# Stage C: uneven step sizes, constant loads moved to the scalar queue, and reordered tensor, scalar and vector work

A Trainium2 kernel in raw Bass, reviewed for correctness before it was run.

## The reference

~~~python
import numpy as np
import jax
import jax.numpy as jnp
def _softmax(x, axis=-1):
    return jax.nn.softmax(x, axis=axis)
def _gelu(x):
    return jax.nn.gelu(x, approximate=True)
def _silu(x):
    return jax.nn.silu(x)
def _sigmoid(x):
    return jax.nn.sigmoid(x)
def _layernorm(x, axis=-1, eps=1e-5):
    m = jnp.mean(x, axis=axis, keepdims=True)
    v = jnp.var(x, axis=axis, keepdims=True)
    return (x - m) / jnp.sqrt(v + eps)
def _scatter_add(tgt, idx, src, axis=0):
    return tgt.at[idx].add(src)
def _segment_sum(src, seg, n):
    return jax.ops.segment_sum(src, seg, n)
kernel_name = 'mk_metaformer_d1_conv_nchw256_0f2dba'
def setup_inputs(seed: int = 0):
    np.random.seed(seed)
    _w = jnp.asarray
    def _rec_inputs():
        import jax
        import jax.numpy as jnp
        _gk = jax.random.key(seed)
        x = -0.0009896 + 1 * jax.random.normal(jax.random.fold_in(_gk, 1), (2, 256, 56, 56), jnp.float32)
        return x
    x = _rec_inputs()
    def _L0_conv_setup():
        import jax, jax.numpy as jnp
        import numpy as np
        K = 7
        NH = 8
        def _window_start(L, k):
            i = jnp.arange(L)
            return jnp.clip(i - k // 2, 0, L - k)
        key = jax.random.key(seed)
        ks = jax.random.split(key, 5)
        B, C, H, W = (2, 256, 56, 56)
        return {'x': jax.random.normal(ks[0], (B, C, H, W), dtype=jnp.float32), 'w_qkv': jax.random.normal(ks[1], (3 * C, C), dtype=jnp.float32) * 0.02, 'b_qkv': jnp.zeros((3 * C,), dtype=jnp.float32), 'rpb': jax.random.normal(ks[2], (NH, 2 * K - 1, 2 * K - 1), dtype=jnp.float32) * 0.02, 'w_proj': jax.random.normal(ks[3], (C, C), dtype=jnp.float32) * 0.02, 'b_proj': jnp.zeros((C,), dtype=jnp.float32)}
    _L0_conv_all = _L0_conv_setup()
    _L0_conv_in = {k: v for k, v in _L0_conv_all.items() if k in ('w_qkv', 'b_qkv', 'rpb', 'w_proj', 'b_proj', )}
    del _L0_conv_all
    def _L0_ffn_setup():
        import jax, jax.numpy as jnp
        import numpy as np
        TOP_K = 2
        key = jax.random.key(seed)
        ks = jax.random.split(key, 4)
        B, L, D, H, E = (8, 4096, 256, 1024, 8)
        s = 0.02
        return {'x': jax.random.normal(ks[0], (B, L, D), jnp.float32), 'Wg': jax.random.normal(ks[1], (D, E), jnp.float32) * s, 'bg': jnp.zeros((E,), jnp.float32), 'W1': jax.random.normal(ks[2], (E, D, H), jnp.float32) * s, 'b1': jnp.zeros((E, H), jnp.float32), 'W2': jax.random.normal(ks[3], (E, H, D), jnp.float32) * s, 'b2': jnp.zeros((E, D), jnp.float32)}
    _L0_ffn_all = _L0_ffn_setup()
    _L0_ffn_in = {k: v for k, v in _L0_ffn_all.items() if k in ('Wg', 'bg', 'W1', 'b1', 'W2', 'b2', )}
    del _L0_ffn_all
    return {
        "x": x,
        "L0_conv_w_qkv": _L0_conv_in["w_qkv"],
        "L0_conv_b_qkv": _L0_conv_in["b_qkv"],
        "L0_conv_rpb": _L0_conv_in["rpb"],
        "L0_conv_w_proj": _L0_conv_in["w_proj"],
        "L0_conv_b_proj": _L0_conv_in["b_proj"],
        "L0_ffn_Wg": _L0_ffn_in["Wg"],
        "L0_ffn_bg": _L0_ffn_in["bg"],
        "L0_ffn_W1": _L0_ffn_in["W1"],
        "L0_ffn_b1": _L0_ffn_in["b1"],
        "L0_ffn_W2": _L0_ffn_in["W2"],
        "L0_ffn_b2": _L0_ffn_in["b2"],
    }
def reference(x, L0_conv_w_qkv, L0_conv_b_qkv, L0_conv_rpb, L0_conv_w_proj, L0_conv_b_proj, L0_ffn_Wg, L0_ffn_bg, L0_ffn_W1, L0_ffn_b1, L0_ffn_W2, L0_ffn_b2):
    import jax
    import jax.numpy as jnp
    def _L0_conv_ref(x, w_qkv, b_qkv, rpb, w_proj, b_proj):
        import jax, jax.numpy as jnp
        import numpy as np
        K = 7
        NH = 8
        def _window_start(L, k):
            i = jnp.arange(L)
            return jnp.clip(i - k // 2, 0, L - k)
        B, C, H, W = x.shape
        d = C // NH
        scale = d ** (-0.5)
        xh = jnp.transpose(x, (0, 2, 3, 1))
        qkv = xh @ w_qkv.T + b_qkv
        qkv = qkv.reshape(B, H, W, 3, NH, d).transpose(3, 0, 4, 1, 2, 5)
        q = qkv[0] * scale
        k = qkv[1]
        v = qkv[2]
        sh = _window_start(H, K)
        sw = _window_start(W, K)
        ri = sh[:, None] + jnp.arange(K)[None, :]
        ci = sw[:, None] + jnp.arange(K)[None, :]
        kw = k[:, :, ri[:, :, None, None], ci[None, None, :, :], :]
        vw = v[:, :, ri[:, :, None, None], ci[None, None, :, :], :]
        attn = jnp.einsum('bnhwd,bnhiwjd->bnhwij', q, kw)
        bih = ri - jnp.arange(H)[:, None] + (K - 1)
        biw = ci - jnp.arange(W)[:, None] + (K - 1)
        bias = rpb[:, bih[:, :, None, None], biw[None, None, :, :]]
        bias = bias.transpose(0, 1, 3, 2, 4)
        attn = attn + bias[None]
        a = jax.nn.softmax(attn.reshape(B, NH, H, W, K * K), axis=-1)
        a = a.reshape(B, NH, H, W, K, K)
        out = jnp.einsum('bnhwij,bnhiwjd->bnhwd', a, vw)
        out = out.transpose(0, 2, 3, 1, 4).reshape(B, H, W, C)
        out = out @ w_proj.T + b_proj
        return jnp.transpose(out, (0, 3, 1, 2))
    def _L0_ffn_ref(x, Wg, bg, W1, b1, W2, b2):
        import jax, jax.numpy as jnp
        import numpy as np
        TOP_K = 2
        B, L, D = x.shape
        E = W1.shape[0]
        xf = x.reshape(-1, D)
        gate_logits = xf @ Wg + bg
        top_w, top_i = jax.lax.top_k(gate_logits, TOP_K)
        top_w = jax.nn.softmax(top_w, axis=-1)
        w_dense = jnp.sum(jax.nn.one_hot(top_i, E, dtype=xf.dtype) * top_w[..., None], axis=1)
        out = jnp.zeros_like(xf)
        for e in range(E):
            h = jax.nn.gelu(xf @ W1[e] + b1[e], approximate=False)
            out = out + w_dense[:, e:e + 1] * (h @ W2[e] + b2[e])
        return out.reshape(B, L, D)
    def _gn(v, G=32, eps=1e-5):
        B_, C_, H_, W_ = v.shape
        g = v.reshape(B_, G, C_ // G, H_, W_)
        m = jnp.mean(g, axis=(2, 3, 4), keepdims=True)
        s = jnp.var(g, axis=(2, 3, 4), keepdims=True)
        return ((g - m) / jnp.sqrt(s + eps)).reshape(v.shape)
    def _ln_c(v, eps=1e-6):
        m = jnp.mean(v, axis=1, keepdims=True)
        s = jnp.var(v, axis=1, keepdims=True)
        return (v - m) / jnp.sqrt(s + eps)
    def _ln_t(v, eps=1e-5):
        m = jnp.mean(v, axis=-1, keepdims=True)
        s = jnp.var(v, axis=-1, keepdims=True)
        return (v - m) / jnp.sqrt(s + eps)
    def _to_tokens(v):
        B_, C_, H_, W_ = v.shape
        return v.reshape(B_, C_, H_ * W_).transpose(0, 2, 1)
    def _from_tokens(t, like):
        B_, C_, H_, W_ = like.shape
        return t.transpose(0, 2, 1).reshape(B_, C_, H_, W_)
    x = x + _L0_conv_ref(_ln_c(x), L0_conv_w_qkv, L0_conv_b_qkv, L0_conv_rpb, L0_conv_w_proj, L0_conv_b_proj)
    t = _to_tokens(x)
    t = t + _L0_ffn_ref(_ln_t(t), L0_ffn_Wg, L0_ffn_bg, L0_ffn_W1, L0_ffn_b1, L0_ffn_W2, L0_ffn_b2)
    x = _from_tokens(t, x)
    return x
_drawn_inputs = setup_inputs
def setup_inputs(seed=0):
    import zlib
    import numpy as np
    out = dict(_drawn_inputs(seed))
    spreads = {'L0_conv_b_qkv': (0.0, 0.1),
     'L0_conv_b_proj': (0.0, 0.1),
     'L0_ffn_bg': (0.0, 0.1),
     'L0_ffn_b1': (0.0, 0.307),
     'L0_ffn_b2': (0.0, 0.1)}
    factors = {'L0_conv_w_qkv': 3.096, 'L0_conv_rpb': 28.237}
    for name, (base, spread) in spreads.items():
        noise = np.random.default_rng([zlib.crc32(name.encode()), seed]).standard_normal(out[name].shape)
        drawn = base * np.exp(spread * noise) if base else spread * noise
        out[name] = jnp.asarray(drawn.astype(out[name].dtype))
    for name, factor in factors.items():
        out[name] = (out[name] * factor).astype(out[name].dtype)
    return out
~~~

## The kernel before

This version passed the check below.

Parts that the change does not touch are left out, as marked.

~~~python
import math
import concourse.bass as bass
from concourse import mybir
from contextlib import ExitStack
F32 = mybir.dt.float32
F16 = mybir.dt.float16
BF16 = mybir.dt.bfloat16
I32 = mybir.dt.int32
U32 = mybir.dt.uint32
ALU = mybir.AluOpType
ACT = mybir.ActivationFunctionType
AX = mybir.AxisListType
B, C, H, W = 2, 256, 56, 56
TOKENS = B * H * W
KC = C // 128
NH, HD, WIN = 8, 32, 7
HALF = WIN // 2
QR, QC = 8, 8
TQ = QR * QC
QT = 112
HP = NH // 2
VW = 4 * HD + 2
VROW = HP * VW
KR, KCOL = QR + WIN - 1, QC + WIN - 1
KEYS = KR * KCOL
BANDS = H // QR
COLS = W // QC
BAND = QR * W
GROUPS = TOKENS // BAND
TPG = BAND // QT
TILES = TOKENS // QT
KC_ROWS = KR // 2
CK = KC_ROWS * KCOL
MODC = 24
NEG = -30000.0
BIAS_R, BIAS_C = KR + HALF * 2, KCOL + HALF * 2
PAD_R, PAD_C = BIAS_R + QR - 1, BIAS_C + QC - 1
RPB = 2 * WIN - 1
E, FH = 8, 1024
HC = FH // 128
ST = 256
CHOICES = 2 * TOKENS
NT = (CHOICES + E * (ST - 1)) // ST
SLOTS = NT * ST
CAP = TOKENS + ST
SPARE = 8 * ST
ROWS = E * CAP + SPARE
TAIL = C
ROW = TAIL + 1 + 2 * E
GPS, XS_RING = 4, 4
STEPS_C = (TOKENS // 128 + GPS - 1) // GPS
LAST_G = TOKENS // 128 - GPS * (STEPS_C - 1)
WSCALE = 64.0
EW = KC * FH
WCH = EW // 2
MAXT = (TOKENS + ST - 1) // ST
def row_offset(r):
    return 0 if r == 0 else (-2 * HALF if r == BANDS - 1 else -HALF)
def key_col(t):
    return min(max(QC * t - HALF, 0), W - KCOL)
def split_on_act(act, w_in, hi):
    act.activation(hi, w_in, ACT.Copy, scale=WSCALE)
    return act.activation(w_in, w_in, ACT.Copy, scale=WSCALE)
def stage_a(nc, x, wqkv, bqk, bv, rpb, w1, ident, rpb_pad, rpb_cols, qk_hi, qk_lo, v_rows, bias, w1s):
    with ExitStack() as c:
        def sb(name, shape, dt):
            return c.enter_context(nc.sbuf_tensor(name, shape, dt))
        def sem(name):
            return c.enter_context(nc.semaphore(name))
# ... lines 70 to 90 left out
        ps_t = c.enter_context(nc.psum_tensor("a_ps_t", [128, KC, 512], F32))
        ps_q = c.enter_context(nc.psum_tensor("a_ps_q", [128, 4, 512], F32))
        ps_v = c.enter_context(nc.psum_tensor("a_ps_v", [128, 2, 512], F32))
        consts = sem("a_consts")
        ident_in = sem("a_ident_in")
        scaled = sem("a_scaled")
# ... lines 97 to 124 left out
        def by_row(t2):
            return t2.rearrange("p (r t w) -> p r t w", r=QR, t=COLS)
        def by_tile(buf, s, m):
            return buf[:, s, m, :].rearrange("p (r w t) -> p r t w", r=QR, t=COLS) if m < 2 else by_row(buf[:, s, m, :])
        def w1_part(n, e, s):
            return w1s[:, bass.ds(e, 1), n, s * WCH:(s + 1) * WCH].rearrange("p a n -> p (a n)")
        with nc.Block() as block:
            @block.sync
            def _(sp):
# ... lines 134 to 153 left out
                load(0, 0)
                sp.dma_start(id_a[:, :], ident).then_inc(ident_in, 16)
                sp.dma_start(w_f[:, :, :], wqkv).then_inc(consts, 16)
                sp.dma_start(b_qk[:, :], bqk).then_inc(consts, 16)
                sp.dma_start(b_v[:, :], bv.to_broadcast([QT, C])).then_inc(consts, 16)
                load(1, BAND)
                for s in range(2):
# ... lines 161 to 180 left out
            def _(dve):
# ... lines 182 to 210 left out
                def step(s, last):
# ... lines 212 to 238 left out
                    for t in range(0, TPG, 2):
                        dve.wait_ge(v_ok, t // 2 + 1)
                        add = dve.tensor_tensor(v_f[:, s, t:t + 2, :],
                                                ps_v[0:QT, t // 2, :].rearrange("p (t c) -> p t c", t=2),
                                                b_v[:, :].rearrange("p (a c) -> p a c", a=1).to_broadcast([QT, 2, C]),
                                                ALU.add)
                        add.then_inc(vf_ok if t else v_read, 1)
                    dve.sem_inc(v_ok, -2)
                normalise(0)
                dve.wait_ge(consts, 48)
                dve.tensor_scalar(w_f[:, :, 0:C], w_f[:, :, 0:C], HD ** -0.5, None, ALU.mult).then_inc(scaled, 1)
                dve.tensor_scalar(b_qk[:, 0:2], b_qk[:, 0:2], HD ** -0.5, None, ALU.mult).then_inc(b_ok, 1)
# ... lines 251 to 389 left out
def stage_b(nc, qk_hi, qk_lo, v_rows, bias, q_mask, k_mask, ident16, attn):
    with ExitStack() as c:
        def sb(name, shape, dt):
            return c.enter_context(nc.sbuf_tensor(name, shape, dt))
        def sem(name):
            return c.enter_context(nc.semaphore(name))
        K2 = 2 * KEYS
        LANES = 2 * TQ
        PVW = 2 * HD + 2
# ... lines 399 to 410 left out
        ps_s = c.enter_context(nc.psum_tensor("b_ps_s", [128, 4, 512], F32))
        ps_p = c.enter_context(nc.psum_tensor("b_ps_p", [128, 2, 1024], F16))
        ps_o = c.enter_context(nc.psum_tensor("b_ps_o", [128, 2, 512], F32))
# ... lines 414 to 436 left out
        TP = 2 * COLS
        SPT = HP // 2
        SPS = COLS * SPT
        STEPS = TP * SPT
        CAST_LAG, READ_LAG, T_LAG, EVAC_LAG, V_LAG = 1, 4, 4, 4, 6
        NORM_LAG, FREE_LAG, STORE_LAG = 8, 9, 10
# ... lines 443 to 446 left out
        with nc.Block() as block:
# ... lines 448 to 589 left out
            def _(dve):
# ... lines 591 to 603 left out
                def pair(off, first, last):
# ... lines 605 to 617 left out
                    def normalise(n):
# ... lines 619 to 621 left out
                        for h in range(2):
                            lanes = slice(h * TQ, (h + 1) * TQ)
                            done = dve.tensor_tensor(
                                o_sb[lanes, n % COLS], heads(n)[lanes, :, h * HD:(h + 1) * HD],
                                inv[lanes, n % 2, :].rearrange("p (a b) -> p a b", b=1).to_broadcast([TQ, HP, HD]),
                                ALU.mult)
                        done.then_inc(scaled, 1)
                    def release():
# ... lines 630 to 632 left out
                        dve.sem_inc(o_free, 1)
                    for k in range(STEPS + (FREE_LAG + 1 if last else 0)):
                        if k < STEPS:
                            bias_and_max(k, 0, off)
# ... lines 637 to 657 left out
            def _(act):
# ... lines 659 to 670 left out
                def pair(r, first, last):
                    used = 0
                    for k in range(STEPS + (STORE_LAG + 1 if last else 0)):
                        if k < STEPS:
                            for u in range(2):
                                exponential(k, u)
                        n = tile_of(earlier(k, STORE_LAG, first))
                        if n is not None:
                            store(r if k >= STORE_LAG else r - 1, n)
                        ev = earlier(k, EVAC_LAG, first)
                        if ev is not None and ev < STEPS:
                            used += 1
                            act.wait_ge(t_ok, used)
                            act.copy(pt_sb[:, ev % 4, :, :].rearrange("p m q -> p (m q)").bitcast(I32),
                                     ps_p[0:CK, ev % 2, :].bitcast(I32)).then_inc(pt_ok, 1)
                    act.sem_inc(m_ok, -2 * STEPS)
                    act.sem_inc(t_ok, -used)
# ... lines 688 to 692 left out
            def _(pool):
                pool.memset(q_st2[:, :, :, :, :].rearrange("p s a h n -> p (s a h n)").bitcast(F32), 0.0).then_inc(q_clear, 1)
                def pair(first, last):
                    used = 0
                    for k in range(STEPS + (CAST_LAG if last else 0)):
                        j = earlier(k, CAST_LAG, first)
                        if j is not None and j < STEPS:
# ... lines 700 to 708 left out
def stage_c(nc, x, attn, wproj, bproj, wg, bg, ident, w2, consts, tri, tok_no, tiles, b1, b2, ident16, x1_out, slots_dram,
            spare, carry, w2s, keep):
    with ExitStack() as c:
        def sb(name, shape, dt):
            return c.enter_context(nc.sbuf_tensor(name, shape, dt))
        def sem(name):
            return c.enter_context(nc.semaphore(name))
        id_c = sb("c_ident", [128, 128], F32)
        w_p = sb("c_w_p", [128, KC, C], F32)
        w_g = sb("c_w_g", [128, KC, E], F32)
        b_f = sb("c_b_f", [128, C], F32)
        b_part = sb("c_b_part", [128, C], BF16)
        b_rows = sb("c_b_rows", [128, C], BF16)
        even = sb("c_even", [128, 128], BF16)
        b_g = sb("c_b_g", [128, E], F32)
        eps = sb("c_eps", [128, 1], F32)
        cf = sb("c_consts", [128, C_CONSTS], F32)
        tri_sb = sb("c_tri", [128, 2, 128], BF16)
        tok_sb = sb("c_tok", [128, STEPS_C * GPS], I32)
        a_sb = sb("c_a", [128, 2, GPS, C], F32)
        x_sb = sb("c_x", [128, 2, GPS, C], F32)
        x1 = sb("c_x1", [128, 2, GPS, C], F32)
        xn = sb("c_xn", [128, 2, GPS, C], F32)
        xs = sb("c_xs", [128, XS_RING, GPS, ROW], I32)
        at = sb("c_at", [128, KC, GPS * 128], F32)
        xt = sb("c_xt", [128, KC, GPS * 128], F32)
        st6 = sb("c_st6", [128, GPS, 6], F32)
        st2 = sb("c_st2", [128, 2, GPS, 2], F32)
        sd = sb("c_sd", [128, 2, GPS], F32)
        rs = sb("c_rs", [128, 2, GPS], F32)
        shift = sb("c_shift", [128, 2, GPS], F32)
        top_i = sb("c_top_i", [128, GPS, 8], U32)
        hot = sb("c_hot", [128, 2, 2 * GPS + 1, E], BF16)
        pos = sb("c_pos", [128, 2 * GPS, E], F32)
        row_f = sb("c_row_f", [128, 2 * GPS], F32)
        slot = sb("c_slot", [128, XS_RING, 2 * GPS], I32)
        w_in = sb("c_w_in", [128, 2, WCH], F32)
        tc = sb("c_tiles", [1, T_CONSTS], F32)
# ... lines 747 to 755 left out
        start = sb("c_start", [1, NT], F32)
        pad_no = sb("c_pad_no", [1, E], I32)
        expert_f = sb("c_expert_f", [1, NT], F32)
        ps_a = c.enter_context(nc.psum_tensor("c_ps_a", [128, KC, 512], F32))
        ps_p = c.enter_context(nc.psum_tensor("c_ps_p", [128, 2, 512], F32))
        ps_x = c.enter_context(nc.psum_tensor("c_ps_x", [128, KC, 512], F32))
        ps_g = c.enter_context(nc.psum_tensor("c_ps_g", [128, 512], F32))
        ps_r = c.enter_context(nc.psum_tensor("c_ps_r", [128, 512], F32))
        iota = cf[:, 0:E]
        base = cf[:, E:2 * E]
        xs16 = xs[:, :, :, :].bitcast(F16)
        xs_f = xs[:, :, :, :].bitcast(F32)
        at_expert = tc[0:1, 0:E + 1]
        tile_no = tc[0:1, E + 1:E + 1 + NT]
        full_at = tc[0:1, E + 1 + NT:E + 1 + NT + MAXT]
        w_ld = sem("c_w_ld")
        b_ld = sem("c_b_ld")
        k_in = sem("c_k_in")
        keep_in = sem("c_keep_in")
        spare_in = sem("c_spare_in")
        ready = sem("c_ready")
        a_in = [sem(f"c_a_in{i}") for i in range(2)]
        x_in = [sem(f"c_x_in{i}") for i in range(2)]
        a_tr = sem("c_a_tr")
        at_ok = sem("c_at_ok")
        p_ok = sem("c_p_ok")
        add_ok = sem("c_add_ok")
# ... lines 783 to 795 left out
        row_ok = sem("c_row_ok")
        st_x1 = [sem(f"c_st_x1{i}") for i in range(2)]
        sent = [sem(f"c_sent{i}") for i in range(XS_RING)]
        w2_ld = [sem(f"c_w2_ld{i}") for i in range(2)]
        w2_hi = sem("c_w2_hi")
        w2_free = sem("c_w2_free")
        pad_ok = sem("c_pad_ok")
        pad_in = sem("c_pad_in")
        def groups(i):
            return GPS if i < STEPS_C - 1 else LAST_G
        def rows(t, i):
            n = groups(i)
            return t[i * GPS * 128:(i * GPS + n) * 128, :].rearrange("(g p) c -> p g c", p=128)
        def sent_before(i):
            return 16 * sum(2 * groups(j) for j in range(i % XS_RING, i, XS_RING))
        def w2_part(n, p):
            e, s = p // 2, p % 2
            return w2s[:, e, n, s * WCH:(s + 1) * WCH]
        parts = [list(range(2 * i, 2 * i + 2)) if i < 3 else [i + 3] for i in range(STEPS_C)]
        with nc.Block() as block:
            @block.sync
            def _(sp):
                def load_a(i):
                    sp.dma_start(a_sb[:, i % 2, 0:groups(i)], rows(attn, i)).then_inc(a_in[i % 2], 16)
                def load_x(i):
                    sp.dma_start(x_sb[:, i % 2, 0:groups(i)], rows(x, i)).then_inc(x_in[i % 2], 16)
                def load_w2(p):
                    sp.dma_start(w_in[:, p % 2], w2[:, p // 2, (p % 2) * WCH:(p % 2 + 1) * WCH]).then_inc(w2_ld[p % 2], 16)
                load_a(0)
                for dst, src in ((id_c[:, :], ident), (w_p[:, :, :], wproj), (w_g[:, :, :], wg)):
                    sp.dma_start(dst, src).then_inc(w_ld, 16)
                sp.dma_start(b_f[:, :], bproj.to_broadcast([128, C])).then_inc(b_ld, 16)
                load_x(0)
                load_a(1)
                load_x(1)
                sp.dma_start(b_g[:, :], bg.to_broadcast([128, E])).then_inc(k_in, 16)
                sp.dma_start(cf[:, :], consts).then_inc(k_in, 16)
                sp.dma_start(tok_sb[:, :], tok_no).then_inc(k_in, 16)
                sp.dma_start(tri_sb[:, :, :], tri).then_inc(k_in, 16)
                sp.dma_start(tc[:, :], tiles).then_inc(k_in, 16)
                for p in range(2):
                    load_w2(p)
                for i in range(2):
                    sp.wait_ge(a_tr, i + 1)
                    load_a(i + 2)
                for i in range(STEPS_C):
                    sp.wait_ge(add_ok, i + 1)
                    sp.dma_start(rows(x1_out, i), x1[:, i % 2, 0:groups(i)]).then_inc(st_x1[i % 2], 16)
                    if i + 2 < STEPS_C:
                        load_x(i + 2)
                    if i + 4 < STEPS_C:
                        sp.wait_ge(a_tr, i + 3)
                        load_a(i + 4)
                    for p in parts[i]:
                        if p + 2 < 2 * E:
                            sp.wait_ge(w2_free, p + 1)
                            load_w2(p + 2)
                    if i == 1:
                        sp.dma_start(keep["id"][:, :], ident16).then_inc(keep_in, 16)
                        sp.dma_start(keep["b1"][:, :], b1).then_inc(keep_in, 16)
                        sp.dma_start(keep["b2"][:, :, :].rearrange("p e c -> p (e c)"), b2.to_broadcast([128, E * C])
                                     ).then_inc(keep_in, 16)
                        sp.dma_start(x1_out[TOKENS:TOKENS + ST, :], x[0:ST, :]).then_inc(spare_in, 16)
                    if 2 <= i < 2 + SPARE // ST:
                        n = E * CAP + (i - 2) * ST
# ... lines 861 to 865 left out
                for s in range(2):
                    sp.wait_ge(st_x1[s], 16 * ((STEPS_C + 1 - s) // 2))
                sp.wait_ge(keep_in, 48)
                sp.wait_ge(spare_in, 16 * (SPARE // ST + 1))
                sp.wait_ge(pad_in, 16 * E)
            @block.tensor
            def _(pe):
                def turn(dst, src, n, done):
                    for k in range(KC):
                        for g in range(n):
                            last = pe.transpose(dst[:, k, g * 128:(g + 1) * 128], src[:, g, k * 128:(k + 1) * 128], id_c[:, :])
                    last.then_inc(done, 1)
                def turn_attention(i):
                    pe.wait_ge(a_in[i % 2], 16 * (i // 2 + 1))
                    if i:
                        pe.wait_ge(at_ok, i)
                    turn(ps_a, a_sb[:, i % 2], groups(i), a_tr)
                def project(i):
                    pe.wait_ge(at_ok, i + 1)
                    if i:
                        pe.wait_ge(add_ok, i)
                    for g in range(groups(i)):
                        out = ps_p[:, g // 2, (g % 2) * C:(g % 2 + 1) * C]
                        pe.matmul(out, even[:, :], b_rows[:, :], start=True, stop=False)
                        for k in range(KC):
                            last = pe.matmul(out, at[:, k, g * 128:(g + 1) * 128], w_p[:, k, :], start=False, stop=k == KC - 1)
                    last.then_inc(p_ok, 1)
                def turn_xn(i):
                    pe.wait_ge(xn_ok, i + 1)
                    if i:
                        pe.wait_ge(xt_ok, i)
                    turn(ps_x, xn[:, i % 2], groups(i), x_tr)
                def rank(i):
                    pe.wait_ge(hot_ok, i + 1)
                    if i:
                        pe.wait_ge(pos_ok, i)
                    n = 2 * groups(i)
                    pe.matmul(ps_r[:, 0:(n + 1) * E], tri_sb[:, 0, :],
                              hot[:, i % 2, 0:n + 1].rearrange("p b e -> p (b e)"), start=True, stop=False)
                    for b in range(1, n + 1):
                        last = pe.matmul(ps_r[:, b * E:(n + 1) * E], tri_sb[:, 1, :],
                                         hot[:, i % 2, 0:n + 1 - b, :].rearrange("p b e -> p (b e)"),
                                         start=False, stop=b == n)
                    last.then_inc(rank_ok, 1)
                def gate_logits(i):
                    pe.wait_ge(xt_ok, i + 1)
                    if i:
                        pe.wait_ge(hot_ok, i)
                    for g in range(groups(i)):
                        for k in range(KC):
                            last = pe.matmul(ps_g[:, g * E:(g + 1) * E], xt[:, k, g * 128:(g + 1) * 128], w_g[:, k, :],
                                             start=k == 0, stop=k == KC - 1)
                    last.then_inc(g_ok, 1)
                pe.wait_ge(w_ld, 48)
                turn_attention(0)
                pe.wait_ge(ready, 1)
                project(0)
                turn_attention(1)
                pe.wait_ge(k_in, 80)
                for i in range(STEPS_C):
                    if i + 1 < STEPS_C:
                        project(i + 1)
                    if i + 2 < STEPS_C:
                        turn_attention(i + 2)
                    turn_xn(i)
                    if i:
                        rank(i - 1)
                    gate_logits(i)
                rank(STEPS_C - 1)
            @block.scalar
            def _(act):
                act.wait_ge(ready, 1)
                def take_attention(i):
                    act.wait_ge(a_tr, i + 1)
                    n = groups(i) * 128
                    act.copy(at[:, :, 0:n], ps_a[:, :, 0:n]).then_inc(at_ok, 1)
                def roots(i):
                    act.wait_ge(var_ok, i + 1)
                    n = groups(i)
                    act.activation(sd[:, i % 2, 0:n], st2[:, i % 2, 0:n, 1], ACT.Sqrt, bias=eps[:, :]).then_inc(sd_ok, 1)
                def normalise(i):
                    act.wait_ge(ab_ok, i + 1)
                    if i >= 2:
                        act.wait_ge(lo_ok, i - 1)
                    for g in range(groups(i)):
                        last = act.activation(xn[:, i % 2, g, :], x1[:, i % 2, g, :], ACT.Identity,
                                              bias=shift[:, i % 2, g:g + 1], scale=rs[:, i % 2, g:g + 1])
                    last.then_inc(xn_ok, 1)
                def high_half(i):
                    n = groups(i)
                    if i >= XS_RING:
                        act.wait_ge(sent[i % XS_RING], sent_before(i))
                    act.wait_ge(xn_ok, i + 1)
                    act.copy(xs16[:, i % XS_RING, 0:n, 0:C], xn[:, i % 2, 0:n]).then_inc(hi_ok, 1)
                def take_xn(i):
                    act.wait_ge(x_tr, i + 1)
                    n = groups(i) * 128
                    act.copy(xt[:, :, 0:n], ps_x[:, :, 0:n]).then_inc(xt_ok, 1)
                def high_w2(p):
                    act.wait_ge(w2_ld[p % 2], 16 * (p // 2 + 1))
                    act.activation(w2_part(0, p), w_in[:, p % 2], ACT.Copy, scale=WSCALE).then_inc(w2_hi, 1)
                take_attention(0)
                take_attention(1)
                for i in range(STEPS_C):
                    roots(i)
                    high_w2(parts[i][0])
                    normalise(i)
                    if i + 2 < STEPS_C:
                        take_attention(i + 2)
                    high_half(i)
                    take_xn(i)
                    for p in parts[i][1:]:
                        high_w2(p)
                act.wait_ge(pad_ok, 1)
                for e in range(E // 2, E):
                    row = act.value_load(pad_no[0:1, e:e + 1], min_val=0, max_val=ROWS - ST)
                    act.dma_start(slots_dram[bass.ds(row, ST), :], spare).then_inc(pad_in, 16)
            @block.gpsimd
            def _(pool):
                def send(i):
                    pool.wait_ge(lo_ok, i + 1)
                    pool.wait_ge(row_ok, i + 1)
                    s = i % XS_RING
                    for b in range(2 * groups(i)):
                        pool.indirect_dma_start(out=slots_dram, out_offset=bass.IndirectOffsetOnAxis(
                            ap=slot[:, s, b:b + 1], axis=0), in_=xs[:, s, b // 2, :], in_offset=None).then_inc(sent[s], 16)
                for i in range(STEPS_C):
                    send(i)
                for s in range(XS_RING):
                    pool.wait_ge(sent[s], sent_before(STEPS_C + (s - STEPS_C) % XS_RING))
            @block.vector
            def _(dve):
                count = [0]
                def link(ins):
                    ins.then_inc(own, 1)
                    count[0] += 1
                    dve.wait_ge(own, count[0])
                def bias_rows():
                    dve.wait_ge(b_ld, 16)
                    dve.memset(b_rows[96:128, :], 0.0)
                    dve.memset(even[:, :], 1.0 / 32)
                    dve.memset(eps[:, :], 1e-5)
                    dve.memset(hot[:, :, :, :].rearrange("p s b e -> p (s b e)").bitcast(F32), 0.0)
                    for n in range(3):
                        link(dve.tensor_copy(b_part[:, :], b_f[:, :]))
                        dve.tensor_copy(b_rows[32 * n:32 * n + 32, :], b_part[32 * n:32 * n + 32, :])
                        if n < 2:
                            link(dve.tensor_tensor(b_f[:, :], b_f[:, :], b_part[:, :], ALU.subtract))
                    dve.wait_ge(k_in, 80)
                    dve.tensor_copy(carry[:, :], base).then_inc(ready, 1)
                def residual(i):
                    s, n = i % 2, groups(i)
                    dve.wait_ge(x_in[s], 16 * (i // 2 + 1))
                    if i >= 2:
                        dve.wait_ge(st_x1[s], 16 * (i // 2))
                        dve.wait_ge(xn_ok, i - 1)
                    dve.wait_ge(p_ok, i + 1)
                    if n == GPS:
                        dve.tensor_tensor(x1[:, s].rearrange("p (b g) c -> p b (g c)", b=2), ps_p[:, :, :],
                                          x_sb[:, s].rearrange("p (b g) c -> p b (g c)", b=2), ALU.add).then_inc(add_ok, 1)
                    else:
                        dve.tensor_tensor(x1[:, s, 0, :], ps_p[:, 0, 0:C], x_sb[:, s, 0, :], ALU.add).then_inc(add_ok, 1)
                    dve.wait_ge(add_ok, i + 1)
                    for g in range(n):
                        last = dve.bn_stats(st6[:, g, :], x1[:, s, g, :])
                    link(last)
                    for g in range(n):
                        last = dve.bn_aggr(st2[:, s, g, :], st6[:, g, :])
                    last.then_inc(var_ok, 1)
                def scales(i):
                    s, n = i % 2, groups(i)
                    dve.wait_ge(sd_ok, i + 1)
                    link(dve.reciprocal(rs[:, s, 0:n], sd[:, s, 0:n]))
                    dve.scalar_tensor_tensor(shift[:, s, 0:n], st2[:, s, 0:n, 0], -1.0, rs[:, s, 0:n], ALU.mult, ALU.mult
                                             ).then_inc(ab_ok, 1)
                def choose(i):
                    r, s, n = i % XS_RING, i % 2, groups(i)
                    dve.wait_ge(g_ok, i + 1)
                    if i >= XS_RING:
                        dve.wait_ge(sent[r], sent_before(i))
                    lg, top = xs_f[:, r, 0:n, TAIL + 1:TAIL + 1 + E], xs_f[:, r, 0:n, TAIL + 1 + E:ROW]
                    if n < GPS:
                        dve.memset(hot[:, s, 2 * n, :], 0.0)
                    link(dve.tensor_tensor(lg, ps_g[:, 0:n * E].rearrange("p (g e) -> p g e", g=n),
                                           b_g[:, :].rearrange("p (a e) -> p a e", a=1).to_broadcast([128, n, E]), ALU.add))
                    for g in range(n):
                        last = dve.max(top[:, g, :], lg[:, g, :])
                    link(last)
                    for g in range(n):
                        last = dve.max_index(top_i[:, g, :], top[:, g, :], lg[:, g, :])
                    link(last)
                    dve.tensor_tensor(hot[:, s, 0:2 * n, :].rearrange("p (g k) e -> p g k e", k=2),
                                      iota.rearrange("p (a b e) -> p a b e", a=1, b=1).to_broadcast([128, n, 2, E]),
                                      top_i[:, 0:n, 0:2].rearrange("p g (k a) -> p g k a", a=1).to_broadcast([128, n, 2, E]),
                                      ALU.is_equal).then_inc(hot_ok, 1)
                def place(i):
                    r, s, n = i % XS_RING, i % 2, 2 * groups(i)
                    dve.wait_ge(rank_ok, i + 1)
                    dve.tensor_tensor(pos[:, 0:n, :], ps_r[:, 0:n * E].rearrange("p (b e) -> p b e", e=E),
                                      carry[:, :].rearrange("p (a e) -> p a e", a=1).to_broadcast([128, n, E]), ALU.add)
                    link(dve.tensor_copy(xs[:, r, 0:n // 2, TAIL], tok_sb[:, i * GPS:i * GPS + n // 2]))
                    dve.tensor_tensor(carry[:, :], ps_r[:, n * E:(n + 1) * E], carry[:, :], ALU.add).then_inc(pos_ok, 1)
                    link(dve.tensor_tensor(pos[:, 0:n, :], pos[:, 0:n, :], hot[:, s, 0:n, :], ALU.mult))
                    link(dve.tensor_reduce(row_f[:, 0:n], pos[:, 0:n, :], AX.X, ALU.add))
                    dve.tensor_copy(slot[:, r, 0:n], row_f[:, 0:n]).then_inc(row_ok, 1)
                def low_half(i):
                    r, n = i % XS_RING, groups(i)
                    dve.wait_ge(hi_ok, i + 1)
                    dve.tensor_tensor(xs16[:, r, 0:n, C:2 * C], xn[:, i % 2, 0:n], xs16[:, r, 0:n, 0:C], ALU.subtract
                                      ).then_inc(lo_ok, 1)
# ... lines 1076 to 1079 left out
                def tables():
                    dve.wait_ge(pos_ok, STEPS_C)
                    dve.tensor_copy(pad_no[:, :], carry[0:1, :]).then_inc(pad_ok, 1)
                    dve.memset(ones[:, :], 1.0)
                    dve.memset(n_end[:, 0:1], 0.0)
                    link(dve.tensor_tensor(cnt[:, :], carry[0:1, :], at_expert[:, 0:E], ALU.subtract))
                    link(dve.tensor_tensor(fill[:, :, :], cnt[:, :].rearrange("p (e a) -> p e a", a=1
                                                                              ).to_broadcast([1, E, MAXT]),
                                           full_at.rearrange("p (a n) -> p a n", a=1).to_broadcast([1, E, MAXT]), ALU.is_gt))
                    link(dve.tensor_reduce(n_t[:, :], fill[:, :, :], AX.X, ALU.add))
                    link(dve.tensor_tensor_scan(n_end[:, 1:E + 1], ones[:, :], n_t[:, :], 0.0, ALU.mult, ALU.add))
                    link(dve.scalar_tensor_tensor(first[:, :], n_end[:, :], -float(ST), at_expert, ALU.mult, ALU.add))
                    link(dve.tensor_tensor(past[:, :, :], tile_no.rearrange("p (t a) -> p t a", a=1).to_broadcast([1, NT, E]),
                                           n_end[:, 1:E + 1].rearrange("p (a e) -> p a e", a=1).to_broadcast([1, NT, E]),
                                           ALU.is_ge))
                    link(dve.tensor_reduce(expert_f[:, :], past[:, :, 0:E - 1], AX.X, ALU.add))
                    dve.tensor_copy(keep["tile_expert"][:, :], expert_f[:, :])
                    link(dve.tensor_tensor(jump[:, :], first[:, 1:E + 1], first[:, 0:E], ALU.subtract))
                    link(dve.tensor_tensor(move[:, :, :], past[:, :, :], jump[:, :].rearrange("p (a e) -> p a e", a=1
                                                                                            ).to_broadcast([1, NT, E]),
                                           ALU.mult))
                    link(dve.tensor_reduce(start[:, :], move[:, :, :], AX.X, ALU.add))
                    link(dve.scalar_tensor_tensor(keep["row_no"][:, :], tile_no, float(ST), start[:, :], ALU.mult, ALU.add))
                bias_rows()
                for i in range(STEPS_C + 2):
                    if i < STEPS_C:
                        residual(i)
                    if i >= 2:
                        place(i - 2)
                    if i < STEPS_C:
                        scales(i)
                    if 1 <= i <= STEPS_C:
                        choose(i - 1)
                        low_half(i - 1)
                    if i < STEPS_C:
                        for p in parts[i]:
                            low_w2(p)
                tables()
def tables():
    import numpy as np
    p = np.arange(128)[:, None]
    route = [np.arange(E)[None] + 0 * p, CAP * np.arange(E)[None] + 0 * p]
    tiles = [CAP * np.arange(E + 1), np.arange(NT), ST * np.arange(MAXT)]
    tri = np.zeros((128, 2, 128), np.float32)
    tri[:, 0, :] = p < np.arange(128)[None]
    tri[:, 1, :] = 1
    spare = np.zeros((ST, ROW), np.int32)
    spare[:, TAIL] = TOKENS + np.arange(ST)
    tok_no = 128 * np.arange(STEPS_C * GPS)[None] + p
    return (np.concatenate(route, 1).astype(np.float32), np.concatenate(tiles)[None].astype(np.float32), tri,
            spare, tok_no.astype(np.int32))
C_CONSTS = 2 * E
T_CONSTS = E + 1 + NT + MAXT
def stage_e(nc, slots_dram, out, w1s, w2s, keep):
    with ExitStack() as c:
        def sb(name, shape, dt):
            return c.enter_context(nc.sbuf_tensor(name, shape, dt))
        def sem(name):
            return c.enter_context(nc.semaphore(name))
        U = 4
        id_e, b1_sb, b2_sb = keep["id"], keep["b1"], keep["b2"]
        tile_expert, row_no = keep["tile_expert"], keep["row_no"]
        xg = sb("e_xg", [128, U, 2, ROW], I32)
        xt = sb("e_xt", [128, 2, 2, 4, 128], F16)
        gf = sb("e_gf", [128, 4, ST], F32)
# ... lines 1145 to 1153 left out
        ps_x = c.enter_context(nc.psum_tensor("e_ps_x", [128, 2 * 4 * 128], F16))
        ps_h = c.enter_context(nc.psum_tensor("e_ps_h", [128, 4, 512], F32))
        ps_y = c.enter_context(nc.psum_tensor("e_ps_y", [128, 2, 512], F32))
# ... lines 1157 to 1175 left out
        with nc.Block() as block:
# ... lines 1177 to 1190 left out
            def _(pool):
# ... lines 1192 to 1206 left out
                def send(j, n):
# ... lines 1208 to 1219 left out
                    for h in range(2):
                        pool.indirect_dma_start(out=out, out_offset=bass.IndirectOffsetOnAxis(
                            ap=xg[:, j, h, TAIL:TAIL + 1], axis=0), in_=y_sb[:, s, h, :], in_offset=None,
                            compute_op=ALU.add).then_inc(y_done, 16)
                pool.memset(euler[:, :], math.e)
# ... lines 1225 to 1242 left out
            def _(pe):
# ... lines 1244 to 1251 left out
                def up(m, e, first):
# ... lines 1253 to 1255 left out
                    for hc in range(HC):
                        if not first or hc >= 4:
                            pe.wait_ge(gs_ok, hc - 3 + (0 if first else HC))
                        n = 0
                        for k in range(KC):
# ... lines 1261 to 1381 left out
def program(nc, t, out):
    def scratch(name, shape, dt):
        return nc.dram_tensor(name, shape, dt, kind="Internal").ap()
# ... lines 1385 to 1391 left out
    with ExitStack() as c:
        w1s = c.enter_context(nc.sbuf_tensor("w1s", [128, E, 2, EW], F16))
        with nc.sbuf_tensor("bias", [2 * TQ, HP, BIAS_R, BIAS_C], F32) as bias:
# ... lines 1395 to 1397 left out
        w2s = c.enter_context(nc.sbuf_tensor("w2s", [128, E, 2, EW], F16))
        carry = c.enter_context(nc.sbuf_tensor("carry", [128, E], F32))
        keep = {n: c.enter_context(nc.sbuf_tensor(f"keep_{n}", shape, dt)) for n, shape, dt in (
# ... lines 1401 to 1405 left out
def kernel(**inputs):
# ... lines 1407 to 1440 left out
    t = {n[3:]: nc.dram_tensor(n, a.shape, mybir.dt.from_np(a.dtype), kind="ExternalInput").ap()
         for n, a in arrays.items()}
    out = nc.dram_tensor("out", [TOKENS + ST, C], F32, kind="ExternalOutput").ap()
# ... lines 1444 to 1447 left out
~~~

## The change

The change shortens the start and the tail of stage C. It replaces equal four-group steps and a one-group remainder with `SIZES = [1, 2] + 11 * [GPS] + [2]`, so the first results arrive sooner and the last step is small. Most constant loads move to the scalar engine's DMA queue, and the waits are split. The transpose of the normalised rows goes ahead of the next attention transpose, and the w2 halves are spread one per step with the remainder at the end.

~~~diff
--- before.py
+++ after.py
@@ -47,10 +47,10 @@
 ROWS = E * CAP + SPARE
 TAIL = C
 ROW = TAIL + 1 + 2 * E
 GPS, XS_RING = 4, 4
-STEPS_C = (TOKENS // 128 + GPS - 1) // GPS
-LAST_G = TOKENS // 128 - GPS * (STEPS_C - 1)
+SIZES = [1, 2] + 11 * [GPS] + [2]
+STEPS_C = len(SIZES)
 WSCALE = 64.0
 EW = KC * FH
 WCH = EW // 2
 MAXT = (TOKENS + ST - 1) // ST
@@ -723,9 +723,9 @@
         b_g = sb("c_b_g", [128, E], F32)
         eps = sb("c_eps", [128, 1], F32)
         cf = sb("c_consts", [128, C_CONSTS], F32)
         tri_sb = sb("c_tri", [128, 2, 128], BF16)
-        tok_sb = sb("c_tok", [128, STEPS_C * GPS], I32)
+        tok_sb = sb("c_tok", [128, TOKENS // 128], I32)
         a_sb = sb("c_a", [128, 2, GPS, C], F32)
         x_sb = sb("c_x", [128, 2, GPS, C], F32)
         x1 = sb("c_x1", [128, 2, GPS, C], F32)
         xn = sb("c_xn", [128, 2, GPS, C], F32)
@@ -769,8 +769,9 @@
         tile_no = tc[0:1, E + 1:E + 1 + NT]
         full_at = tc[0:1, E + 1 + NT:E + 1 + NT + MAXT]
         w_ld = sem("c_w_ld")
         b_ld = sem("c_b_ld")
+        g_ld = sem("c_g_ld")
         k_in = sem("c_k_in")
         keep_in = sem("c_keep_in")
         spare_in = sem("c_spare_in")
         ready = sem("c_ready")
@@ -801,18 +802,19 @@
         w2_free = sem("c_w2_free")
         pad_ok = sem("c_pad_ok")
         pad_in = sem("c_pad_in")
         def groups(i):
-            return GPS if i < STEPS_C - 1 else LAST_G
+            return SIZES[i]
+        def begin(i):
+            return sum(SIZES[:i])
         def rows(t, i):
-            n = groups(i)
-            return t[i * GPS * 128:(i * GPS + n) * 128, :].rearrange("(g p) c -> p g c", p=128)
+            return t[begin(i) * 128:begin(i + 1) * 128, :].rearrange("(g p) c -> p g c", p=128)
         def sent_before(i):
             return 16 * sum(2 * groups(j) for j in range(i % XS_RING, i, XS_RING))
         def w2_part(n, p):
             e, s = p // 2, p % 2
             return w2s[:, e, n, s * WCH:(s + 1) * WCH]
-        parts = [list(range(2 * i, 2 * i + 2)) if i < 3 else [i + 3] for i in range(STEPS_C)]
+        parts = [[i] if i < STEPS_C - 2 else [2 * i - 12, 2 * i - 11] for i in range(STEPS_C)]
         with nc.Block() as block:
             @block.sync
             def _(sp):
                 def load_a(i):
@@ -821,19 +823,12 @@
                     sp.dma_start(x_sb[:, i % 2, 0:groups(i)], rows(x, i)).then_inc(x_in[i % 2], 16)
                 def load_w2(p):
                     sp.dma_start(w_in[:, p % 2], w2[:, p // 2, (p % 2) * WCH:(p % 2 + 1) * WCH]).then_inc(w2_ld[p % 2], 16)
                 load_a(0)
-                for dst, src in ((id_c[:, :], ident), (w_p[:, :, :], wproj), (w_g[:, :, :], wg)):
-                    sp.dma_start(dst, src).then_inc(w_ld, 16)
-                sp.dma_start(b_f[:, :], bproj.to_broadcast([128, C])).then_inc(b_ld, 16)
                 load_x(0)
                 load_a(1)
                 load_x(1)
-                sp.dma_start(b_g[:, :], bg.to_broadcast([128, E])).then_inc(k_in, 16)
-                sp.dma_start(cf[:, :], consts).then_inc(k_in, 16)
-                sp.dma_start(tok_sb[:, :], tok_no).then_inc(k_in, 16)
-                sp.dma_start(tri_sb[:, :, :], tri).then_inc(k_in, 16)
-                sp.dma_start(tc[:, :], tiles).then_inc(k_in, 16)
+                sp.dma_start(w_g[:, :, :], wg).then_inc(g_ld, 16)
                 for p in range(2):
                     load_w2(p)
                 for i in range(2):
                     sp.wait_ge(a_tr, i + 1)
@@ -915,26 +910,36 @@
                         for k in range(KC):
                             last = pe.matmul(ps_g[:, g * E:(g + 1) * E], xt[:, k, g * 128:(g + 1) * 128], w_g[:, k, :],
                                              start=k == 0, stop=k == KC - 1)
                     last.then_inc(g_ok, 1)
-                pe.wait_ge(w_ld, 48)
+                pe.wait_ge(w_ld, 32)
                 turn_attention(0)
                 pe.wait_ge(ready, 1)
                 project(0)
                 turn_attention(1)
-                pe.wait_ge(k_in, 80)
+                pe.wait_ge(g_ld, 16)
                 for i in range(STEPS_C):
                     if i + 1 < STEPS_C:
                         project(i + 1)
+                    turn_xn(i)
                     if i + 2 < STEPS_C:
                         turn_attention(i + 2)
-                    turn_xn(i)
+                    if i == 1:
+                        pe.wait_ge(k_in, 80)
                     if i:
                         rank(i - 1)
                     gate_logits(i)
                 rank(STEPS_C - 1)
             @block.scalar
             def _(act):
+                act.dma_start(id_c[:, :], ident).then_inc(w_ld, 16)
+                act.dma_start(w_p[:, :, :], wproj).then_inc(w_ld, 16)
+                act.dma_start(b_f[:, :], bproj.to_broadcast([128, C])).then_inc(b_ld, 16)
+                act.dma_start(b_g[:, :], bg.to_broadcast([128, E])).then_inc(k_in, 16)
+                act.dma_start(cf[:, :], consts).then_inc(k_in, 16)
+                act.dma_start(tri_sb[:, :, :], tri).then_inc(k_in, 16)
+                act.dma_start(tok_sb[:, :], tok_no).then_inc(k_in, 16)
+                act.dma_start(tc[:, :], tiles).then_inc(k_in, 16)
                 act.wait_ge(ready, 1)
                 def take_attention(i):
                     act.wait_ge(a_tr, i + 1)
                     n = groups(i) * 128
@@ -967,16 +972,15 @@
                 take_attention(0)
                 take_attention(1)
                 for i in range(STEPS_C):
                     roots(i)
-                    high_w2(parts[i][0])
                     normalise(i)
+                    for p in parts[i]:
+                        high_w2(p)
+                    take_xn(i)
                     if i + 2 < STEPS_C:
                         take_attention(i + 2)
                     high_half(i)
-                    take_xn(i)
-                    for p in parts[i][1:]:
-                        high_w2(p)
                 act.wait_ge(pad_ok, 1)
                 for e in range(E // 2, E):
                     row = act.value_load(pad_no[0:1, e:e + 1], min_val=0, max_val=ROWS - ST)
                     act.dma_start(slots_dram[bass.ds(row, ST), :], spare).then_inc(pad_in, 16)
@@ -1000,20 +1004,19 @@
                     ins.then_inc(own, 1)
                     count[0] += 1
                     dve.wait_ge(own, count[0])
                 def bias_rows():
-                    dve.wait_ge(b_ld, 16)
                     dve.memset(b_rows[96:128, :], 0.0)
                     dve.memset(even[:, :], 1.0 / 32)
                     dve.memset(eps[:, :], 1e-5)
                     dve.memset(hot[:, :, :, :].rearrange("p s b e -> p (s b e)").bitcast(F32), 0.0)
+                    dve.wait_ge(b_ld, 16)
                     for n in range(3):
                         link(dve.tensor_copy(b_part[:, :], b_f[:, :]))
-                        dve.tensor_copy(b_rows[32 * n:32 * n + 32, :], b_part[32 * n:32 * n + 32, :])
+                        last = dve.tensor_copy(b_rows[32 * n:32 * n + 32, :], b_part[32 * n:32 * n + 32, :])
                         if n < 2:
                             link(dve.tensor_tensor(b_f[:, :], b_f[:, :], b_part[:, :], ALU.subtract))
-                    dve.wait_ge(k_in, 80)
-                    dve.tensor_copy(carry[:, :], base).then_inc(ready, 1)
+                    last.then_inc(ready, 1)
                 def residual(i):
                     s, n = i % 2, groups(i)
                     dve.wait_ge(x_in[s], 16 * (i // 2 + 1))
                     if i >= 2:
@@ -1039,8 +1042,11 @@
                     dve.scalar_tensor_tensor(shift[:, s, 0:n], st2[:, s, 0:n, 0], -1.0, rs[:, s, 0:n], ALU.mult, ALU.mult
                                              ).then_inc(ab_ok, 1)
                 def choose(i):
                     r, s, n = i % XS_RING, i % 2, groups(i)
+                    if i == 0:
+                        dve.wait_ge(k_in, 80)
+                        link(dve.tensor_copy(carry[:, :], base))
                     dve.wait_ge(g_ok, i + 1)
                     if i >= XS_RING:
                         dve.wait_ge(sent[r], sent_before(i))
                     lg, top = xs_f[:, r, 0:n, TAIL + 1:TAIL + 1 + E], xs_f[:, r, 0:n, TAIL + 1 + E:ROW]
@@ -1062,9 +1068,9 @@
                     r, s, n = i % XS_RING, i % 2, 2 * groups(i)
                     dve.wait_ge(rank_ok, i + 1)
                     dve.tensor_tensor(pos[:, 0:n, :], ps_r[:, 0:n * E].rearrange("p (b e) -> p b e", e=E),
                                       carry[:, :].rearrange("p (a e) -> p a e", a=1).to_broadcast([128, n, E]), ALU.add)
-                    link(dve.tensor_copy(xs[:, r, 0:n // 2, TAIL], tok_sb[:, i * GPS:i * GPS + n // 2]))
+                    link(dve.tensor_copy(xs[:, r, 0:n // 2, TAIL], tok_sb[:, begin(i):begin(i + 1)]))
                     dve.tensor_tensor(carry[:, :], ps_r[:, n * E:(n + 1) * E], carry[:, :], ALU.add).then_inc(pos_ok, 1)
                     link(dve.tensor_tensor(pos[:, 0:n, :], pos[:, 0:n, :], hot[:, s, 0:n, :], ALU.mult))
                     link(dve.tensor_reduce(row_f[:, 0:n], pos[:, 0:n, :], AX.X, ALU.add))
                     dve.tensor_copy(slot[:, r, 0:n], row_f[:, 0:n]).then_inc(row_ok, 1)
@@ -1124,9 +1130,9 @@
     tri[:, 0, :] = p < np.arange(128)[None]
     tri[:, 1, :] = 1
     spare = np.zeros((ST, ROW), np.int32)
     spare[:, TAIL] = TOKENS + np.arange(ST)
-    tok_no = 128 * np.arange(STEPS_C * GPS)[None] + p
+    tok_no = 128 * np.arange(TOKENS // 128)[None] + p
     return (np.concatenate(route, 1).astype(np.float32), np.concatenate(tiles)[None].astype(np.float32), tri,
             spare, tok_no.astype(np.int32))
 C_CONSTS = 2 * E
 T_CONSTS = E + 1 + NT + MAXT
~~~

## The check

The check is the build for the chip, then a run in the instruction-level simulator with its race detector on. The run must end, and the outputs must be finite and agree with the reference within bounds. The ways it can end:

A. it passes
B. a data race: two accesses to the same memory (SBUF, PSUM or DRAM) that nothing orders, a PSUM bank conflict among them
C. a semaphore race: a wait that different increments can meet, or an increment or clear that is not ordered with a wait and can change what the wait sees
D. deadlock or hang: instructions wait on each other for ever, whether the build finds the cycle, the simulator stops, or the run times out
E. NaN or inf turns up in an output or on the way
F. wrong values: finite, but they differ from the reference by more than the check allows
G. a read of memory that was never written or still holds another tile's data, or an access out of bounds
H. the build refuses the kernel: no space, an operand or instruction that the hardware rules do not allow, or a check of the builder such as low-precision accumulation
I. the chip stops the program with an error

## The review, before the run

**Step arithmetic.** The sizes sum to 1 + 2 + 44 + 2 = 49 = 6272 / 128, and `STEPS_C` is 14. `begin(i)` gives contiguous row ranges. `tok_sb`, `tok_no` and the slice `tok_sb[:, begin(i):begin(i + 1)]` all agree on 49 columns. `parts` yields 0..11, then [12, 13] and [14, 15], so each of the 16 halves appears once. The final `st_x1` waits are 16·7 for both slots, and each slot gets seven stores.

**Constant loads.** `w_ld` gets two DMAs against a wait of 32, `g_ld` one against 16, `b_ld` one against 16, and `k_in` five against 80. The vector engine waits for `k_in` in `choose(0)`, before `b_g`, `iota`, `base` and later `tok_sb`. The tensor engine waits before `rank(0)`, the first use of `tri_sb`. `carry` is linked in `choose(0)` at trip 1 and first used by `place(0)` at trip 2. `ready` now sits on the last `b_rows` copy, after the `even` and `eps` memsets on the same engine. These are safe.

**Reordered engines.**
- `at`: `project(i + 1)` still precedes `turn_attention(i + 2)` on the tensor engine, so `a_tr` covers its overwrite.
- `xt`: `gate_logits(i - 1)` precedes `turn_xn(i)`, so `x_tr` covers it.
- `xn`: `lo_ok`, plus the scalar engine's own earlier `x_tr` wait, covers slot reuse.
- `take_xn(i)` before `take_attention(i + 2)` matches the new tensor order, so no cycle appears.
- `w_in`: sync trip k waits for `w2_free` from vector trip k, while the load is needed at scalar trip k + 2. The double parts at trips 12 and 13 also resolve.

**Rings.** `sent_before` sums the actual `groups(j)`. `choose` clears `hot[:, s, 2 * n, :]` for every short step. Row 8 stays zero for full steps. `place(i - 1)` has already waited for the older rank, so the clear does not race it.

**PSUM.** Rank groups of 24 or 40 columns stay in one bank and start with `start=True`. `project` with two groups fills all 512 columns of `ps_p[:, 0, :]`, which is legal.

**Least trusted place: `residual` on short steps.** The old code had one short step and it held one group. The unchanged branch still assumes that:

`if n == GPS:` handles four groups, and `else:` runs `dve.tensor_tensor(x1[:, s, 0, :], ps_p[:, 0, 0:C], x_sb[:, s, 0, :], ALU.add)`.

With n = 2, at trips 1 and 13, only group 0 is written. `project(1)` computes columns 256..511 of `ps_p` bank 0 and `load_x(1)` loads group 1 of `x_sb`, but nothing combines them.

At trip 1, s = 1, and this is the first use of that `x1` slot. So `x1[:, 1, 1, :]` has never been written as part of `c_x1`. The next readers cover both groups:
- `for g in range(n): last = dve.bn_stats(st6[:, g, :], x1[:, s, g, :])`
- the store of `x1[:, i % 2, 0:groups(i)]` to `rows(x1_out, i)`
- `normalise(1)`

All semaphores are satisfied, so nothing stops these reads. The bytes are either never-written NaN or leftovers of a stage A or B buffer whose allocation has ended. The simulator would refuse the leftovers.

At trip 13 the same slot holds group 1 of trip 11. That would give finite but wrong rows, and it comes much later. Trip 0 has n = 1 and is correct.

The letter turns on how the read is reported: as uninitialised data, as NaN, or, if old bytes pass silently, as wrong values. The unwritten read comes first in every case.

Chances: A 2%, B 2%, C 1%, D 2%, E 22%, F 10%, G 59%, H 1%, I 1%.

Forecast: G

## The result

The version read memory that it had not written, or went out of bounds.

~~~text
RuntimeError: Attempt to read data for sbuf tensor c_x1 (id: 62) accessed memory that's uninitialized
~~~

## The repair

A later version passed the same check. Against the failing version:

~~~diff
--- before.py
+++ after.py
@@ -1021,19 +1021,20 @@
                     dve.wait_ge(x_in[s], 16 * (i // 2 + 1))
                     if i >= 2:
                         dve.wait_ge(st_x1[s], 16 * (i // 2))
                         dve.wait_ge(xn_ok, i - 1)
                     dve.wait_ge(p_ok, i + 1)
                     if n == GPS:
                         dve.tensor_tensor(x1[:, s].rearrange("p (b g) c -> p b (g c)", b=2), ps_p[:, :, :],
                                           x_sb[:, s].rearrange("p (b g) c -> p b (g c)", b=2), ALU.add).then_inc(add_ok, 1)
                     else:
-                        dve.tensor_tensor(x1[:, s, 0, :], ps_p[:, 0, 0:C], x_sb[:, s, 0, :], ALU.add).then_inc(add_ok, 1)
+                        dve.tensor_tensor(x1[:, s, 0:n, :].rearrange("p g c -> p (g c)"), ps_p[:, 0, 0:n * C],
+                                          x_sb[:, s, 0:n, :].rearrange("p g c -> p (g c)"), ALU.add).then_inc(add_ok, 1)
                     dve.wait_ge(add_ok, i + 1)
                     for g in range(n):
                         last = dve.bn_stats(st6[:, g, :], x1[:, s, g, :])
                     link(last)
                     for g in range(n):
                         last = dve.bn_aggr(st2[:, s, g, :], st6[:, g, :])
                     last.then_inc(var_ok, 1)
                 def scales(i):
                     s, n = i % 2, groups(i)
~~~

## Why

**The fault.** The change makes step sizes uneven with `SIZES = [1, 2] + 11 * [GPS] + [2]`, so two steps now hold two groups. The vector engine's `residual` was left as it was. Its full branch, `if n == GPS:`, adds all four groups. Its other branch adds exactly one:

`dve.tensor_tensor(x1[:, s, 0, :], ps_p[:, 0, 0:C], x_sb[:, s, 0, :], ALU.add).then_inc(add_ok, 1)`

Before the change this was correct. The 49 groups went in twelve steps of four and one of one, so the only short step had n = 1 and index 0 was the whole step.

**How the message comes about.**
- Trip 0 has n = 1 and s = 0. The else branch writes `x1[:, 0, 0, :]`, and all of trip 0's readers take one group.
- Trip 1 has n = 2 and s = 1, the first use of slot 1 of `c_x1`. `project(1)` fills columns 0..511 of `ps_p` bank 0 and `load_x(1)` brings two groups. The else branch then writes only `x1[:, 1, 0, :]`.
- The add raises `add_ok` to 2 all the same, so everything that waits for it goes on.
- `for g in range(n):` runs `bn_stats` on `x1[:, 1, 1, :]`. The sync engine's store, `x1[:, i % 2, 0:groups(i)]`, reads the same bytes. Nothing in stage C has written them.

The tool names `c_x1` and calls the memory uninitialized, which fits. It names no instruction, so whether `bn_stats` or the store made the refused read is not settled.

Trip 13 has the same omission: n = 2 and s = 1. Group 1 of that slot was last written at trip 11, so the read would return finite rows of other tokens (not run). The first failure hides this one.

**The repair.** All its changed lines are in the else branch. The add now covers `x1[:, s, 0:n, :]`, `ps_p[:, 0, 0:n * C]` and `x_sb[:, s, 0:n, :]`, with the group and channel dimensions merged. For n = 1 that is 256 columns, as before. For n = 2 it is 512 columns. `project` places group g at `ps_p[:, g // 2, (g % 2) * C:(g % 2 + 1) * C]`, so groups 0 and 1 are exactly the 512 columns of bank 0.

This is a cure. The missing residual sum is now computed, at trip 1 and at trip 13 alike, where filling the slot with zeros would only have quieted the read. The repaired version passed the same check, values included, with nothing else altered. The moved constant loads, the split waits and the reordered engine work therefore did not cause the failure.

The repaired branch holds for n up to 2. A step of three groups would ask for 768 columns of a 512-column bank, while `project` puts the third group in bank 1. `SIZES` has no such step.

## On a chip

Yes, there would be harm: nothing in the code stops the reads, so tokens 256..383 would be computed from whatever bytes lay in that slot, and tokens 6144..6271 from rows left by trip 11. This rests on the code alone; no run on a chip is shown.

## The review in hindsight

The review named the cause and the letter. The deciding step was to leave the changed lines and ask what unchanged code still took from the old sizes: "The old code had one short step and it held one group. The unchanged branch still assumes that". It then put n = 2 into the else branch, saw that only group 0 is written, and noted that trip 1 is the first use of slot 1, which separates an unwritten read from the stale one at trip 13.

One small slip did not matter. "Rank groups of 24 or 40 columns" counts only the short steps; with (2n + 1) · 8 columns a full step has 72, which also fits in one bank.

## What to carry to other kernels

When a change makes a constant step size vary, search the unchanged code for every branch on that size and put each new value through it. An else branch written for "the remainder" may really mean "exactly one". Compare the extent that is written with the extents that later readers take, since a semaphore counts that the write happened and not how much it covered. Check first use of a ring slot and reuse separately: here the same omission leaves unwritten bytes at the first and old data at the second.
